# A change to a kernel

A Trainium2 kernel in Tile for eight cores. Each change is traced through the code before it is run; then its result is given, and at the end why.

## The inputs

From the reference program:

~~~python
kernel_name = 'mk_vit_tower_cls_d1_tok_img1024_r4_c0a0ec'
~~~

The reference program's inputs, by name, type and shape, before any split over the cores:

~~~text
x: bfloat16 [128, 3, 64, 64]
cls_tok: bfloat16 [1, 1, 256]
L0_tok_W: bfloat16 [256, 768]
L0_tok_b: bfloat16 [256]
L0_tok_pos_emb: bfloat16 [16, 256]
L0_attn_wq: bfloat16 [256, 256]
L0_attn_wk_a: bfloat16 [64, 256]
L0_attn_wk_b: bfloat16 [256, 64]
L0_attn_wv_a: bfloat16 [64, 256]
L0_attn_wv_b: bfloat16 [256, 64]
L0_attn_wo: bfloat16 [256, 256]
L0_ffn_Wq: bfloat16 [256, 1024]
L0_ffn_bq: bfloat16 [1024]
L0_ffn_Wk: bfloat16 [256, 1024]
L0_ffn_bk: bfloat16 [1024]
L0_ffn_Wv: bfloat16 [256, 1024]
L0_ffn_bv: bfloat16 [1024]
L0_ffn_Wr: bfloat16 [256, 16]
L0_ffn_br: bfloat16 [16]
L0_ffn_Wo: bfloat16 [256, 256]
L0_ffn_bo: bfloat16 [256]
~~~

## The kernel

This version passes the check below.

~~~python
import numpy as np
import ml_dtypes
import concourse.bass as bass
from concourse import mybir
BF = mybir.dt.bfloat16
F32 = mybir.dt.float32
HF = mybir.dt.float16
AF = mybir.ActivationFunctionType
OP = mybir.AluOpType
AX = mybir.AxisListType
ORDER = (
    "w_t.0 w_t.0 w_t.1 w_t.1 w_t.2 w_t.2 x_r.0 x_t.0 x_t.0 x_r.1 x_t.1 x_t.1 x_r.2 x_t.2 x_t.2 pt_b.0 "
    "pt_b.1 pt.0.0 pt.0.1 pt.0.2 pt.1.0 pt.1.1 pt.1.2 ms.0 ms.1 ms.2 ms.3 ms.4 ms.5 ms.6 ms.7 ms.8 ms.9 "
    "ln_hb.0.0 ln_j.0.0 w_kv w_kv w_kv ln_hb.1.0 ln_j.1.0 ln_sq.0.0 ln_sq.1.0 ln_var.0.0 ln_ln.0.0 w_kv2 "
    "w_kv2 w_q w_q ln_var.1.0 ln_exp.0.0 ln_ln.1.0 w_ab w_ab ln_x.0.0 ln_exp.1.0 p_k.0 p_k.0 p_q.0 p_q.0 "
    "ln_x.1.0 p_lat.0 p_lat.0 kb.0.0 kb.0.1 kb.0.2 kb.0.3 kb.0.4 kb.0.5 kb.0.6 kb.0.7 kb.0.8 lt8.0.0 "
    "lt8.0.1 prk.0 nat.0.0 nat.0.1 st_mm.0 p_q.1 p_q.1 p_k.1 p_k.1 p_lat.1 p_lat.1 mx.0.0 mx.0.0 mx.0.1 "
    "mx.0.1 a_mt.0 a_mt.0 a_fin.0 a_fin.0 a_fin.0 a_fin.0 lt8.1.0 lt8.1.1 prk.1 v_mm.0.0 v_ev.0.0 "
    "v_mm.0.1 v_mask.0.0 v_ev.0.1 v_mask.0.1 kb.1.0 kb.1.1 kb.1.2 kb.1.3 kb.1.4 kb.1.5 kb.1.6 kb.1.7 "
    "kb.1.8 v_mm.0.2 v_ev.0.2 v_mask.0.2 v_mm.0.3 v_mask.0.3 v_cls.0 v_cls.0 den.0 pcb.0 nat.1.0 nat.1.1 "
    "mx.1.0 mx.1.0 mx.1.1 mx.1.1 prv.0 den_ln.0 den_exp.0 pv.0 pv.0 on.0 st_mm.1 a_mt.1 a_mt.1 a_fin.1 "
    "a_fin.1 a_fin.1 a_fin.1 w_late w_late w_late w_bo a_wo.0 v_mm.1.0 v_mm.1.1 v_ev.1.0 v_mask.1.0 "
    "ln_hb.0.1 ln_j.0.1 v_ev.1.1 v_mask.1.1 v_mm.1.2 v_mm.1.3 v_cls.1 v_cls.1 ln_sq.0.1 ln_var.0.1 den.1 "
    "pcb.1 v_ev.1.2 v_mask.1.2 v_mask.1.3 ln_ln.0.1 prv.1 den_ln.1 ln_exp.0.1 den_exp.1 pv.1 pv.1 "
    "ln_x.0.1 on.1 a_wo.1 f_xs.0 qkv.0.0 qkv.0.0 ln_hb.1.1 ln_j.1.1 f_lg.0 f_lg.0 f_lg.0 f_lg.0 f_lg.0 "
    "f_lg.0 qkv.0.1 qkv.0.1 ln_sq.1.1 ln_var.1.1 qkv.0.2 qkv.0.2 ln_ln.1.1 f_dx.0 f_dx.0 f_dx.0 qkv.0.3 "
    "qkv.0.3 ln_exp.1.1 qkv.0.4 qkv.0.4 ln_x.1.1 qkv.0.5 qkv.0.5 qkv.0.6 qkv.0.6 f_xs.1 f_bsel.0 f_bsel.0 "
    "qkv.0.7 qkv.0.7 sel.0.1 f_lg.1 f_lg.1 f_lg.1 f_lg.1 f_lg.1 f_lg.1 sel.0.0 qkv.1.0 qkv.1.0 selb.0.1 "
    "selk.0.0 selk.0.1 selk.0.2 selk.0.3 qkv.1.1 qkv.1.1 selb.0.0 f_dx.1 f_dx.1 f_dx.1 sel.0.2 qkv.1.2 "
    "qkv.1.2 qkv.1.3 qkv.1.3 selb.0.2 s2.0 qkv.1.4 qkv.1.4 selvt.0 sm_a.0 sm_a.0 sm_a.0 qkv.1.5 qkv.1.5 "
    "f_bsel.1 f_bsel.1 qkv.1.6 qkv.1.6 qkv.1.7 qkv.1.7 sm_b.0 sm_b.0 sm_b.0 sm_b.0 ptz.0.0 ptz.0.1 "
    "ptz.0.2 ptz.0.3 w_fo w_fo sel.1.1 sel.1.0 selb.1.1 selk.1.0 selk.1.1 selk.1.2 selk.1.3 selb.1.0 "
    "f_hs.0 f_hb.0.0 f_hb.0.1 f_resid.0.0 f_resid.0.1 f_out.0 f_ob.0.0 f_ob.0.1 sel.1.2 selb.1.2 s2.1 "
    "f_y.0.0 f_ye.0.0 f_y.0.1 f_ye.0.1 snd.0 rcv.0 sm_a.1 sm_a.1 sm_a.1 selvt.1 f_hs.1 f_hb.1.0 f_hb.1.1 "
    "f_resid.1.0 f_resid.1.1 sm_b.1 sm_b.1 sm_b.1 sm_b.1 ptz.1.0 ptz.1.1 ptz.1.2 ptz.1.3 f_out.1 f_ob.1.0 "
    "f_ob.1.1 f_y.1.0 f_ye.1.0 f_y.1.1 f_ye.1.1 snd.1 snd.2 rcv.1 rcv.2 "
)
ENG = dict(kv.split("=") for kv in (
    "kb.0.6=a kb.0.7=a q.0=a lat.0=a vm.0.0=p vm.0.1=d vm.0.2=p vm.0.3=x qz.0.0=a qz.0.1=p kk.0.0=a "
    "kk.0.1=a ptz.0.3=a ob.0.1=a y.0.1=a dn.0.0=a dn.0.1=a dn.0.2=a dn.0.3=a dn.0.5=a dn.0.7=a kb.1.6=a "
    "kb.1.7=a q.1=a lat.1=a vm.1.0=p vm.1.1=d vm.1.2=p vm.1.3=x qz.1.0=a qz.1.1=p kk.1.0=a kk.1.1=a "
    "ptz.1.3=a ob.1.1=a y.1.1=a dn.1.0=a dn.1.1=a dn.1.2=a dn.1.3=a dn.1.5=a dn.1.7=a hbb.0.0=a hs.0=p "
    "lt8.0.0=p lt8.0.1=a prk.0=p w_t.0=a w_t.2=a x_t.1=a kb.0.5=p kk.0.2=p ptz.0.2=p hb.0.0=a w_late=a "
    "w_fo=a "
).split())
SLOTS = []
def input_shard_spec():
    return {"x": (("core_a", "core_b", "hbm"), None, None, None)}
def _consts():
    p = np.arange(128)
    cb = np.zeros((128, 816), np.float32)
    cb[:, 0:128] = (p[:, None] // 16) == (p[None, :] // 16)
    for c in range(2):
        cb[p, 128 + c * 128 + c * 8 + p // 16] = 1.0
        cb[c * 8 + p // 16, 384 + c * 128 + p] = 1.0
    cb[:, 657:665] = (p[:, None] % 8) == np.arange(8)[None, :]
    cb[:, 665:681] = 16 - np.arange(16)[None, :]
    cb[p // 64 * 64 + p % 8 * 8 + p // 8 % 8, 688 + p] = 1.0
    cf = np.zeros((128, 17), np.float32)
    cf[:, 0:8] = (p[:, None] // 16) == np.arange(8)[None, :]
    cf[:, 8:12] = (p[:, None] % 4) == np.arange(4)[None, :]
    cf[:, 12] = 16 - p // 8
    cf[:, 16] = 1e-5
    return cb.astype(ml_dtypes.bfloat16), cf
def kernel(tc, ins, outs):
    nc = tc.nc
    pe, dve, act, pool = nc.tensor, nc.vector, nc.scalar, nc.gpsimd
    cbn, cfn = _consts()
    T = 136
    HALVES = (0, 1)
    with (
        tc.tile_pool(name="s", bufs=1) as sp,
        tc.tile_pool(name="zp", bufs=1, space=bass.MemoryType.PSUM) as zp,
        tc.tile_pool(name="pp", bufs=1, space=bass.MemoryType.PSUM) as pp,
        tc.manual_schedule(engines={mybir.EngineType.PE, mybir.EngineType.Pool, mybir.EngineType.DVE, mybir.EngineType.Activation}),
    ):
        cnt = [0]
        def sb(shape, dt=BF, name=None):
            cnt[0] += 1
            return sp.tile(shape, dt, name=f"{name or 't'}_{cnt[0]}")
        def two(shape, dt=BF, name=None):
            return [sb(shape, dt, name) for _ in HALVES]
        nps = [0]
        def ps(shape, dt=F32):
            cnt[0] += 1
            i = nps[0]
            nps[0] += 1
            slot = SLOTS[i] if i < len(SLOTS) else i % 6
            return pp.tile(shape, dt, name=f"p{cnt[0]}", tag=f"w{slot}")
        def cp(key, out, in_):
            {"a": act.copy, "d": dve.tensor_copy, "p": pool.tensor_copy}[ENG.get(key, "d")](out, in_)
        def sc(key, out, in_, scalar):
            if ENG.get(key) == "p":
                pool.tensor_scalar(out=out, in0=in_, scalar1=scalar, scalar2=None, op0=OP.mult)
            elif ENG.get(key, "d") == "a":
                act.activation(out, in_, AF.Copy, scale=scalar)
            else:
                dve.tensor_scalar(out=out, in0=in_, scalar1=scalar, scalar2=None, op0=OP.mult)
        def mm(out, lhsT, rhs, start, stop=True):
            pe.matmul(out, lhsT=lhsT, rhs=rhs, start=start, stop=stop, skip_group_check=True)
        def bn(ap):
            return ap.rearrange("p c (b n) -> p c b n", n=17)
        z = [zp.tile([128, 2, 256], F32, name=f"z{s}") for s in HALVES]
        def warm(n):
            d = ps([128, 512])
            for _ in range(n):
                mm(d[:], wz[:, 0:128], wz[:], True)
        def fl(ap):
            return ap.rearrange("p a b -> p (a b)")
        act.preload_act_table_set("natural_log_exp_and_others")
        wz = sb([128, 512], BF, "wz")
        dve.memset(wz[:], 0.0)
        for _ in range(5):
            mm(z[1][:].rearrange("p a b -> p (a b)"), wz[:, 0:128], wz[:], True)
        pos18 = sb([128, 256], BF, "pos18")
        dve.memset(pos18[:], 0.0)
        R18 = sb([128, 17], BF, "R18")
        dve.memset(R18[:], 0.0)
        dve.memset(R18[0:16, :], 1.0)
        dve.memset(R18[32:33, 1:17], 1.0)
        dve.memset(R18[64:65, 0:1], 1.0)
        ident = sb([128, 128], BF, "ident")
        identh = sb([128, 128], HF, "identh")
        pool.memset(ident[:], 1.0)
        pool.affine_select(out=ident[:], in_=ident[:], pattern=[[-1, 128]], compare_op=OP.is_equal, fill=0.0,
                           base=0, channel_multiplier=1)
        pool.affine_select(out=R18[0:16, :], in_=R18[0:16, :], pattern=[[-1, 17]], compare_op=OP.is_equal, fill=0.0,
                           base=1, channel_multiplier=1)
        ident = ident[:]
        R18 = R18[:]
        cbd = nc.inline_tensor(cbn, name="const_bf")
        cfd = nc.inline_tensor(cfn, name="const_f32")
        cb = sb([128, 816], BF, "cb")
        cf = sb([128, 17], F32, "cf")
        xs = sb([128, 3, 512], BF, "xs")
        W = sb([128, 2, 768], BF, "W")
        x = ins["x"]
        wv_ = ins["L0_tok_W"][:, :].rearrange("(c p) f -> p c f", p=128)
        nc.sync.dma_start(out=W[:, :, 0:256], in_=wv_[:, :, 0:256])
        nc.scalar.dma_start(out=W[:, :, 256:768], in_=wv_[:, :, 256:768])
        for c in range(3):
            (nc.scalar if c == 1 else nc.sync).dma_start(
                out=xs[:, c, :], in_=x[:, c].rearrange("b (g i) w -> b g (i w)", g=8))
        nc.sync.dma_start(out=pos18[0:16, :], in_=ins["L0_tok_pos_emb"][:, :])
        nc.sync.dma_start(out=cf[:], in_=cfd[:, :])
        nc.gpsimd.dma_start(out=pos18[32:33, :], in_=ins["L0_tok_b"][:].unsqueeze(0))
        nc.gpsimd.dma_start(out=pos18[64:65, :], in_=ins["cls_tok"][0, :, :])
        wab = sb([128, 256], BF, "wab")
        nc.sync.dma_start(out=wab[0:64, :], in_=ins["L0_attn_wk_a"][:, :])
        nc.sync.dma_start(out=wab[64:128, :], in_=ins["L0_attn_wv_a"][:, :])
        wq = sb([128, 2, 256], BF, "wq")
        nc.sync.dma_start(out=wq[:], in_=ins["L0_attn_wq"][:, :].rearrange("(c p) f -> p c f", p=128))
        wkvb = sb([128, 2, 128], BF, "wkvb")
        nc.sync.dma_start(out=wkvb[:, :, 0:64], in_=ins["L0_attn_wk_b"][:, :].rearrange("(c p) f -> p c f", p=128))
        nc.sync.dma_start(out=wkvb[:, :, 64:128], in_=ins["L0_attn_wv_b"][:, :].rearrange("(c p) f -> p c f", p=128))
        nc.sync.dma_start(out=cb[:], in_=cbd[:, :])
        wo = sb([128, 2, 256], BF, "wo")
        nc.sync.dma_start(out=wo[:], in_=ins["L0_attn_wo"][:, :].rearrange("(c p) f -> p c f", p=128))
        wf_raw = []
        for n in ("q", "k", "v"):
            w = sb([128, 2, 1024], BF, "wf" + n)
            nc.sync.dma_start(out=w[:], in_=ins["L0_ffn_W" + n][:, :].rearrange("(c p) f -> p c f", p=128))
            wf_raw.append(w)
        wfo = sb([128, 2, 256], BF, "wfo")
        nc.sync.dma_start(out=wfo[:], in_=ins["L0_ffn_Wo"][:, :].rearrange("(c p) f -> p c f", p=128))
        bT = sb([128, 24], BF, "bT")
        for i, n in enumerate(("q", "k", "v")):
            nc.sync.dma_start(out=bT[:, 8 * i:8 * i + 8], in_=ins["L0_ffn_b" + n][:].rearrange("(p d) -> p d", d=8))
        wrb = sb([128, 2, 16], BF, "wrb")
        nc.sync.dma_start(out=wrb[:], in_=ins["L0_ffn_Wr"][:, :].rearrange("(c p) f -> p c f", p=128))
        brb = sb([128, 16], BF, "brb")
        pool.memset(brb[:], 0.0)
        nc.sync.dma_start(out=brb[0:1, :], in_=ins["L0_ffn_br"][:].unsqueeze(0))
        bob = sb([128, 2], BF, "bob")
        bof = sb([128, 2], F32, "bof")
        with nc.allow_non_contiguous_dma(reason="one bias vector"):
            nc.sync.dma_start(out=bob[:], in_=ins["L0_ffn_bo"][:].rearrange("(c p) -> p c", p=128))
        blk16 = cb[:, 0:128]
        BD = cb[:, 128:384].rearrange("p (c h) -> p c h", c=2)
        clsD = cb[:, 384:640].rearrange("p (c f) -> p c f", c=2)
        I8m = cb[:, 657:665]
        it16 = cb[:, 665:681]
        eps = cf[:, 16:17]
        oneJ = sb([128, 256], BF, "oneJ")
        negJ = sb([128, 128], BF, "negJ")
        pool.memset(oneJ[:], 1.0 / 256)
        pool.memset(negJ[:], -1.0 / 256)
        pool.tensor_copy(identh[:], ident)
        one1 = sb([128, 128], BF, "one1")
        pool.memset(one1[:], 1.0)
        c17 = sb([128, 8], BF, "c17")
        pool.memset(c17[:], 17.0)
        qk = two([128, 2, 2, T + 16], HF, "qk")
        Vp32 = two([128, 2, 8, 32], BF, "Vp32")
        P32 = two([128, 8, 32], BF, "P32")
        PTz = two([128, 8, 4, 17], BF, "PTz")
        for s in HALVES:
            dve.memset(qk[s][:, :, :, T:T + 16], 0.0)
        WT = sb([128, 6, 256], BF, "WT")
        xT = sb([128, 3, 2, 64, 4], BF, "xT")
        xr = sb([128, 3, 4, 8, 16], BF, "xr")
        def wm(i):
            for _ in range(i):
                mm(z[1][:].rearrange("p a b -> p (a b)"), wz[:, 0:128], wz[:], True)
        def w_t(c):
            tp = ps([128, 2, 256], BF)
            for k in range(2):
                for hc in range(2):
                    pe.transpose(tp[:, k, hc * 128:hc * 128 + 128], W[:, hc, (c * 2 + k) * 128:(c * 2 + k + 1) * 128], ident)
            yield
            cp(f"w_t.{c}", WT[:, c * 2:c * 2 + 2, :], tp[:])
        def x_r(c):
            (pool if ENG.get(f"xr.{c}") == "p" else dve).tensor_copy(
                xr[:, c], xs[:, c, :].rearrange("p (i w j) -> p w i j", i=8, w=4))
        def x_t(c):
            tp = ps([128, 4, 128], BF)
            for w_ in range(4):
                pe.transpose(tp[:, w_, :], xr[:, c, w_].rearrange("p i j -> p (i j)"), ident)
            yield
            cp(f"x_t.{c}", xT[:, c], tp[:].rearrange("p w (t h) -> p h t w", h=2))
        def pt_b(s):
            for hc in range(2):
                mm(z[s][:, hc, 0:T].rearrange("p (b n) -> p b n", n=17), pos18[:, hc * 128:hc * 128 + 128],
                   R18.unsqueeze(1).to_broadcast([128, 8, 17]), hc == 0)
        def pt(s, c):
            for ch in (c * 2, c * 2 + 1):
                for hc in range(2):
                    mm(z[s][:, hc, 0:T].rearrange("p (b n) -> p b n", n=17)[:, :, 1:17], WT[:, ch, hc * 128:hc * 128 + 128],
                       xT[:, c, ch % 2].rearrange("p (b g) w -> p b (g w)", g=4)[:, s * 8:s * 8 + 8], False)
        sqs = two([128, 2, T], BF, "sq")
        rstds = two([128, T], F32, "rstd")
        vars_ = [None, None]
        def ln_hb(s, k):
            cp(f"hb.{s}.{k}", (hb1, hb2)[k][s][:], z[s][:, :, 0:T])
        def ln_j(s, k):
            hb = (hb1, hb2)[k]
            for hc in range(2):
                for kc in range(2):
                    mm(z[s][:, hc, 0:T], negJ[:], hb[s][:, kc, :], False)
        def ln_sq(s, k):
            act.activation(sqs[s][:], z[s][:, :, 0:T], AF.Square)
        def ln_var(s, k):
            vars_[s] = ps([128, T])
            for kc in range(2):
                mm(vars_[s][:], oneJ[:, 0:128], sqs[s][:, kc, :], kc == 0, kc == 1)
        def ln_ln(s, k):
            act.activation(rstds[s][:], vars_[s][:], AF.Ln, bias=eps)
        def ln_exp(s, k):
            act.activation(rstds[s][:], rstds[s][:], AF.Exp, scale=-0.5)
        def ln_x(s, k):
            dve.tensor_tensor(out=(xn, xn2)[k][s][:], in0=z[s][:, :, 0:T], in1=rstds[s][:].unsqueeze(1).to_broadcast([128, 2, T]), op=OP.mult)
        hb1 = two([128, 2, T], BF, "hb1")
        xn = two([128, 2, T], HF, "xn")
        wabT = sb([128, 2, 128], BF, "wabT")
        woT = sb([128, 2, 256], BF, "woT")
        wqT = sb([128, 2, 256], BF, "wqT")
        wkT = sb([64, 2, 128], BF, "wkT")
        wkkT = sb([128, 2, 256], HF, "wkkT")
        wvT = sb([128, 2, 128], BF, "wvT")
        pool.memset(wvT[:], 0.0)
        wrf = sb([128, 2, 16], F32, "wrf")
        wfo2 = sb([128, 2, 256], BF, "wfo2")
        def w_ab():
            tp = ps([128, 2, 128], BF)
            for c in range(2):
                pe.transpose(tp[:, c, :], wab[:, c * 128:c * 128 + 128], ident)
            yield
            cp("w_ab", wabT[:], tp[:])
        def w_q():
            tp = ps([128, 2, 256], BF)
            for ic in range(2):
                for oc in range(2):
                    pe.transpose(tp[:, ic, oc * 128:oc * 128 + 128], wq[:, oc, ic * 128:ic * 128 + 128], ident)
            yield
            cp("w_q", wqT[:], tp[:])
        def w_kv():
            tp = ps([128, 2, 128], BF)
            for oc in range(2):
                pe.transpose(tp[:, oc, :], wkvb[:, oc, :], ident)
            yield
            dve.tensor_copy(wkT[:], tp[0:64])
            yield
            act.copy(wvT[64:128], tp[64:128])
        def w_kv2():
            tp = ps([128, 2, 256])
            for ic in range(2):
                mm(tp[:, ic, :], wab[0:64, ic * 128:ic * 128 + 128], fl(wkT[:]), ic == 0)
            yield
            cp("w_kv2", wkkT[:], tp[:])
        def w_late():
            tp = ps([128, 2, 256], BF)
            for c in range(2):
                for oc in range(2):
                    pe.transpose(tp[:, c, oc * 128:oc * 128 + 128], wo[:, oc, c * 128:c * 128 + 128], ident)
            yield
            cp("w_late", woT[:], tp[:])
            yield
            pool.tensor_copy(wrf[:], wrb[:])
        def w_bo():
            pool.tensor_copy(bof[:], bob[:])
        def w_fo():
            tp = ps([128, 2, 256])
            for c in range(2):
                mm(tp[:, c, :], cb[:, 688:816], wfo[:, c, :], c == 0)
            yield
            cp("w_fo", wfo2[:], tp[:])
        lat = two([128, T], HF, "lat")
        lat8 = two([128, 8, 8, 16], HF, "lat8")
        Kblk = two([128, 2, 8, 136], HF, "Kblk")
        prod = two([128, 2, T], HF, "prod")
        m = two([128, 2, 128], HF, "m")
        Vb = two([128, 8, 2, 128], HF, "Vb")
        vcls = two([128, 2, 8], F32, "vcls")
        mT = two([128, 8, 32], HF, "mT")
        Pt = two([128, 2, T], HF, "Pt")
        Pc = two([128, T], HF, "Pc")
        prodv = two([128, 2, T], HF, "prodv")
        rden = two([128, 2, T], F32, "rden")
        On = two([128, 2, T], HF, "On")
        stp = [None, None]
        def p_lat(s):
            tp = ps([128, T])
            for kc in range(2):
                mm(tp[:], wabT[:, kc, :], xn[s][:, kc, :], kc == 0, kc == 1)
            yield
            cp(f"lat.{s}", lat[s][:], tp[:])
        def p_q(s):
            tq = ps([128, 2, 256])
            for c in range(2):
                for kc in range(2):
                    mm(tq[:, c, 0:T], wqT[:, kc, c * 128:c * 128 + 128], xn[s][:, kc, :], c == 0 and kc == 0, kc == 1)
            yield
            cp(f"q.{s}", qk[s][:, 0, :, 0:T], tq[:, :, 0:T])
        def p_k(s):
            tk = ps([128, 2, 256])
            for c in range(2):
                for kc in range(2):
                    mm(tk[:, c, 0:T], wkkT[:, kc, c * 128:c * 128 + 128], xn[s][:, kc, :], c == 0 and kc == 0, kc == 1)
            yield
            cp(f"k.{s}", qk[s][:, 1, :, 0:T], tk[:, :, 0:T])
        def kb(s, h):
            kv = bn(qk[s][:, 1, :, 0:T])
            if h == 8:
                dve.tensor_tensor(out=Kblk[s][:, :, :, 128:136], in0=kv[:, :, :, 0:1].to_broadcast([128, 2, 8, 8]),
                                  in1=cf[:, 0:8].unsqueeze(1).unsqueeze(1).to_broadcast([128, 2, 8, 8]), op=OP.mult)
            else:
                sc(f"kb.{s}.{h}", Kblk[s][:, :, :, h * 16:h * 16 + 16], kv[:, :, :, 1:17], cf[:, h:h + 1])
        def lt8(s, g):
            lv = lat[s][:].rearrange("p (b n) -> p b n", n=17)[:, g * 4:g * 4 + 4, 1:17]
            cp(f"lt8.{s}.{g}", lat8[s][:, g * 4:g * 4 + 4], lv.unsqueeze(2).to_broadcast([128, 4, 8, 16]))
        def prk(s):
            kv = bn(qk[s][:, 1, :, 0:T])
            (pool if ENG.get(f"prk.{s}") == "p" else dve).tensor_tensor(
                out=bn(prod[s][:]), in0=bn(qk[s][:, 0, :, 0:T]),
                in1=kv[:, :, :, 0:1].to_broadcast([128, 2, 8, 17]), op=OP.mult)
        nats = {}
        def nat(s, g):
            nats[s, g] = ps([128, 272])
            for c in range(2):
                for b4 in range(4):
                    b = g * 4 + b4
                    mm(nats[s, g][32 * b4:32 * b4 + 32, c * 136:c * 136 + 136],
                       qk[s][:, 0, c, b * 17:b * 17 + 32], Kblk[s][:, c, b, :], c == 0, c == 1)
        def mx(s, g):
            nv = nats[s, g][:].rearrange("p (c f) -> p c f", c=2)
            mv = m[s][:, g, 0:16].rearrange("p (c h) -> p c h", c=2)
            dve.tensor_reduce(out=mv, in_=nv[:, :, 0:128].rearrange("p c (h k) -> p c h k", k=16), axis=AX.X, op=OP.max)
            yield
            dve.tensor_tensor(out=mv, in0=mv, in1=nv[:, :, 128:136], op=OP.max)
        def st_mm(s):
            st = ps([128, 2, 256])
            stp[s] = st
            for c in range(2):
                for b in range(8):
                    mm(st[:, c, b * 17:b * 17 + 17], Kblk[s][:, c, b, 0:128], qk[s][:, 0, c, b * 17:b * 17 + 17],
                       b == 0 and c == 0, False)
        def a_mt(s):
            mTp = ps([128, 2, 128], HF)
            for g in range(2):
                pe.transpose(mTp[:, g, :], m[s][:, g, :], identh[:])
            yield
            act.activation(mT[s][:].rearrange("p b n -> p (b n)"), mTp[:].rearrange("p g n -> p (g n)"), AF.Copy, scale=-1.0)
        def a_fin(s):
            mTv = mT[s][:, :, 0:17]
            st = stp[s]
            for c in range(2):
                mm(st[:, c, 0:T].rearrange("p (b n) -> p b n", n=17), clsD[:, c, :], mTv, False)
            yield
            act.activation(Pt[s][:], st[:, :, 0:T], AF.Exp, scale=0.25)
            sc = ps([128, T])
            yield
            for c in range(2):
                mm(sc[:], BD[:, c, :], prod[s][:, c, :], c == 0, False)
            mm(sc[:].rearrange("p (b n) -> p b n", n=17), ident, mTv, False)
            yield
            act.activation(Pc[s][:], sc[:], AF.Exp, scale=0.25)
        vps = {}
        vts = {}
        def v_mm(s, q):
            vps[s, q] = ps([128, 4, 128])
            for i in range(2):
                mm(vps[s, q][:, i * 2:i * 2 + 2, :], lat8[s][:, q * 2 + i].rearrange("p h k -> p (h k)"), wvT[:], i == 0)
        def v_ev(s, q):
            vts[s, q] = sb([128, 4, 128], HF)
            act.copy(vts[s, q][:], vps[s, q][:])
        def v_mask(s, q):
            e = ENG.get(f"vm.{s}.{q}", "p")
            (pool if e == "p" else dve).tensor_tensor(
                out=Vb[s][:, q * 2:q * 2 + 2].rearrange("p a b f -> p (a b) f"), in0=(vps if e == "x" else vts)[s, q][:],
                in1=blk16.unsqueeze(1).to_broadcast([128, 4, 128]), op=OP.mult)
        def v_cls(s):
            vcp = ps([128, 2, 8])
            for c in range(2):
                mm(vcp[:, c, :], wvT[:, c, :], lat[s][:, 0:T:17], c == 0)
            yield
            act.copy(vcls[s][:], vcp[:])
        dens = [None, None]
        pcbs = [None, None]
        ops = [None, None]
        def den(s):
            dens[s] = ps([128, 2, 256])
            for c in range(2):
                mm(dens[s][:, c, 0:T], blk16, Pt[s][:, c, :], c == 0, False)
                mm(dens[s][:, c, 0:T], clsD[:, c, :], Pc[s][:], False)
        def den_ln(s):
            act.activation(rden[s][:], dens[s][:, :, 0:T], AF.Ln)
        def den_exp(s):
            act.activation(rden[s][:], rden[s][:], AF.Exp, scale=-1.0)
        def pcb(s):
            pcbs[s] = ps([128, 2, 256])
            for c in range(2):
                mm(pcbs[s][:, c, 0:T], clsD[:, c, :], Pc[s][:], c == 0)
        def prv(s):
            dve.tensor_tensor(out=bn(prodv[s][:]), in0=bn(pcbs[s][:, :, 0:T]),
                              in1=vcls[s][:].unsqueeze(3).to_broadcast([128, 2, 8, 17]), op=OP.mult)
        def pv(s):
            ops[s] = ps([128, 2, 256])
            for c in range(2):
                for b in range(8):
                    mm(ops[s][:, c, b * 17:b * 17 + 17], Vb[s][:, b, c, :], Pt[s][:, c, b * 17:b * 17 + 17], b == 0 and c == 0, False)
            yield
            for c in range(2):
                mm(ops[s][:, c, 0:T], ident, prodv[s][:, c, :], False)
        def on(s):
            dve.tensor_tensor(out=On[s][:], in0=ops[s][:, :, 0:T], in1=rden[s][:], op=OP.mult)
        def a_wo(s):
            for hc in range(2):
                for c in range(2):
                    mm(z[s][:, hc, 0:T], woT[:, c, hc * 128:hc * 128 + 128], On[s][:, c, :], False)
        hb2 = two([128, 2, T], BF, "hb2")
        xn2 = two([128, 2, T], HF, "xn2")
        Sel = two([128, 8, 8, 4], BF, "Sel")
        Dn = two([128, 24, T], BF, "Dn")
        bsel = two([128, 2, 24], F32, "bsel")
        dv = two([128, 8, 4], BF, "dv")
        def qkv(s, jj):
            tp = ps([128, 3, T])
            for k in range(3):
                i, db = divmod(jj * 3 + k, 8)
                for kc in range(2):
                    mm(tp[:, k, :], wf_raw[i][:, kc, db::8], xn2[s][:, kc, :], k == 0 and kc == 0, kc == 1)
            yield
            cp(f"dn.{s}.{jj}", Dn[s][:, jj * 3:jj * 3 + 3, :], tp[:])
        xsum = two([128, 2, 8], F32, "xsum")
        def f_xs(s):
            dve.tensor_reduce(out=xsum[s][:], in_=bn(xn2[s][:]), axis=AX.X, op=OP.add)
        def f_lg(s):
            lgp = ps([8, 16])
            mm(lgp[:], c17[:], brb[:], True, False)
            for kc in range(2):
                mm(lgp[:], xsum[s][:, kc, :], wrf[:, kc, :], False, kc == 1)
            lg = sb([8, 16], F32, "lg")
            yield
            dve.tensor_copy(lg[:], lgp[:])
            mx_ = sb([8, 8], F32, "mx")
            yield
            dve.max(out=mx_[:], in_=lg[:])
            sel = sb([8, 16], F32, "sel")
            yield
            dve.scalar_tensor_tensor(out=sel[:], in0=lg[:], scalar=mx_[:, 3:4], in1=it16[0:8, :], op0=OP.is_ge, op1=OP.mult)
            vals = sb([8, 8], F32, "vals")
            yield
            dve.max(out=vals[:], in_=sel[:])
            yield
            dve.tensor_tensor(out=dv[s][0:8], in0=vals[:, 0:4].unsqueeze(1).to_broadcast([8, 8, 4]),
                              in1=ident[0:8, 0:8].unsqueeze(2).to_broadcast([8, 8, 4]), op=OP.mult)
        def f_dx(s):
            dxp = ps([128, 32])
            mm(dxp[:], one1[:], dv[s][:].rearrange("p b j -> p (b j)"), True)
            eq = sb([128, 8, 4], BF, "eq")
            yield
            dve.tensor_scalar(out=eq[:].rearrange("p b j -> p (b j)"), in0=dxp[:], scalar1=cf[:, 12:13], scalar2=None, op0=OP.is_equal)
            yield
            dve.tensor_tensor(out=Sel[s][:], in0=eq[:].unsqueeze(2).to_broadcast([128, 8, 8, 4]),
                              in1=I8m.unsqueeze(1).unsqueeze(3).to_broadcast([128, 8, 8, 4]), op=OP.mult)
        def f_bsel(s):
            bp = ps([128, 2, 24])
            for g in range(2):
                for b4 in range(4):
                    mm(bp[32 * b4:32 * b4 + 32, g, :], Sel[s][:, g * 4 + b4].rearrange("p d j -> p (d j)"), bT[:], g == 0)
            yield
            act.copy(bsel[s][:], bp[:])
        yps = [None, None]
        def f_resid(s, g):
            if g == 0:
                yps[s] = [z[s][0:68, 0, :], z[s][0:68, 1, :]]
            elif s == 1:
                yps[s][1] = ps([68, 256])[:]
            if True:
                tk = slice(g * 68, g * 68 + 68)
                yv = yps[s][g]
                mm(yv, hs[s][:, tk], oneJ[:], g == 0 or s == 1, False)
                for kc in range(2):
                    mm(yv[:, kc * 128:kc * 128 + 128], hb2b[s][:, kc, tk], ident, False, False)
        hs = two([128, T], BF, "hs")
        hb2b = two([128, 2, T], BF, "hb2b")
        def f_hs(s):
            (pool if ENG.get(f"hs.{s}") == "p" else dve).tensor_tensor(out=hs[s][:], in0=hb1[s][:, 0, :], in1=hb1[s][:, 1, :], op=OP.add)
        def f_hb(s, kc):
            e = ENG.get(f"hbb.{s}.{kc}")
            if e == "a":
                act.activation(hb2b[s][:, kc, :], hb2[s][:, kc, :], AF.Identity, bias=bof[:, kc:kc + 1])
            else:
                (pool if e == "p" else dve).tensor_scalar(
                    out=hb2b[s][:, kc, :], in0=hb2[s][:, kc, :], scalar1=bof[:, kc:kc + 1], scalar2=None, op0=OP.add)
        Kb = two([128, 2, 8, 4, 17], BF, "Kb")
        Kc = two([128, 2, 8, 17], BF, "Kc")
        Qc = two([128, 288], BF, "Qc")
        for s in HALVES:
            dve.memset(Qc[s][:, 272:288], 0.0)
        Vs = two([128, 2, 8, 32], BF, "Vs")
        Ob = two([128, 2, T], BF, "Ob")
        Y = two([68, 2, 256], BF, "Y")
        sps = {}
        def sel(s, i):
            sps[s, i] = ps([128, 2, 8, 17])
            for g in range(2):
                for b4 in range(4):
                    b = g * 4 + b4
                    mm(sps[s, i][32 * b4:32 * b4 + 32, g], Sel[s][:, b].rearrange("p d j -> p (d j)"),
                       Dn[s][:, i * 8:i * 8 + 8, b * 17:b * 17 + 17], g == 0)
        def selb(s, i):
            dst = (Qc[s][:, 0:272].rearrange("p (g a n) -> p g a n", g=2, a=8), Kc[s][:], Vp32[s][:, :, :, 0:17])[i]
            dve.tensor_tensor(out=dst, in0=sps[s, i][:], in1=bsel[s][:, :, i * 8:i * 8 + 8].unsqueeze(3).to_broadcast([128, 2, 8, 17]), op=OP.add)
        def selk(s, j):
            sc(f"kk.{s}.{j}", Kb[s][:, :, :, j, :], Kc[s][:], cf[:, 8 + j:9 + j])
        def selvt(s):
            dve.transpose(out=Vs[s][:].rearrange("p g a d -> p (g a d)"), in_=Vp32[s][:].rearrange("p g a k -> p (g a k)"))
        s2s = [None, None]
        m2 = two([128, 8], F32, "m2")
        e2 = two([128, 8, 17], F32, "e2")
        s1 = two([128, 8], F32, "s1")
        PT = two([128, 8, 32], BF, "PT")
        def s2(s):
            s2s[s] = ps([128, 8, 17])
            for g in range(2):
                for db in range(8):
                    for b4 in range(4):
                        r = slice(32 * b4, 32 * b4 + 32)
                        o = (g * 8 + db) * 17
                        mm(s2s[s][r, g * 4:g * 4 + 4, :], Qc[s][r, o:o + 32], Kb[s][r, g, db], g == 0 and db == 0, db == 7)
        def sm_a(s):
            dve.tensor_reduce(out=m2[s][:], in_=s2s[s][:], axis=AX.X, op=OP.max)
            yield
            dve.tensor_tensor(out=e2[s][:], in0=s2s[s][:], in1=m2[s][:].unsqueeze(2).to_broadcast([128, 8, 17]), op=OP.subtract)
            yield
            act.activation(e2[s][:], e2[s][:], AF.Exp, scale=0.125)
        def sm_b(s):
            dve.tensor_reduce(out=s1[s][:], in_=e2[s][:], axis=AX.X, op=OP.add)
            yield
            dve.reciprocal(out=s1[s][:], in_=s1[s][:])
            yield
            dve.tensor_tensor(out=P32[s][:, :, 0:17], in0=e2[s][:], in1=s1[s][:].unsqueeze(2).to_broadcast([128, 8, 17]), op=OP.mult)
            yield
            dve.transpose(out=PT[s][:].rearrange("p a q -> p (a q)"), in_=P32[s][:].rearrange("p a k -> p (a k)"))
        def ptz(s, q):
            r = slice(32 * q, 32 * q + 32)
            cp(f"ptz.{s}.{q}", PTz[s][r, :, q, :], PT[s][r, :, 0:17])
        ots = {}
        def f_out(s):
            ot = [ps([128, T]) for _ in range(2)]
            for g in range(2):
                for j in range(4):
                    mm(ot[j // 2][64 * (j % 2):64 * (j % 2) + 64, g * 68:g * 68 + 68],
                       Vs[s][:, g].rearrange("p a f -> p (a f)")[:, j::4], PTz[s][:, g * 4 + j].rearrange("p b q -> p (b q)"),
                       g == 0)
            ots[s] = ot
        def f_ob(s, j):
            cp(f"ob.{s}.{j}", Ob[s][:, j, :], ots[s][j][:])
        def f_y(s, g):
            if True:
                for jp in range(2):
                    mm(yps[s][g], Ob[s][:, jp, g * 68:g * 68 + 68], wfo2[:, jp, :], False, jp == 1)
        def f_ye(s, j):
            cp(f"y.{s}.{j}", Y[s][:, j, :], yps[s][j])
        fills = [(t[s][:], 0.0) for s in HALVES for t in (m, Vp32, P32, PTz, dv)]
        def ms(i):
            pool.memset(*fills[i])
        pieces = ((0, 0, 2), (1, 0, 1), (1, 1, 1))
        every = [sb([68, 8, 256 * n], BF, "every") for _, _, n in pieces]
        ov = outs[0].rearrange("b n d -> (b n) d").rearrange("(r s g p) d -> s g p r d", r=8, s=2, g=2)
        with tc.collective(replica_groups=[list(range(8))], shared_outs=[e[:] for e in every], sems=3) as cc:
            def snd(i):
                s, g, n = pieces[i]
                cc.remote_dma_broadcast_einops(every[i][:], Y[s][:, g:g + n, :].rearrange("p g f -> p (g f)"),
                                               remote_sem=cc.sems[i], repeat="R p f -> S p R f")
            def rcv(i):
                s, g, n = pieces[i]
                cc.wait_inc(cc.sems[i], 16, acquire=[every[i][:]])
                for k in range(n):
                    (nc.scalar if i == 2 else nc.sync).dma_start(
                        out=ov[s, g + k], in_=every[i][:, :, k * 256:k * 256 + 256])
            fns = dict(locals())
            live = {}
            for tok in ORDER.split():
                if tok not in live:
                    f = tok.split(".")
                    live[tok] = fns[f[0]](*[int(v) for v in f[1:]])
                    if live[tok] is None:
                        continue
                next(live[tok], None)
~~~

## The check

Each version is built for the chip and then run in the instruction-level simulator with its race detector on. The run must end, and the outputs must be finite and agree with the reference within bounds. A version can fail by a data race, a semaphore race, a deadlock, NaN or inf, wrong values, a read of memory that it has not written, or a refusal by the build. The simulator fills memory that was never written with NaN and refuses most reads of bytes that still belong to an earlier tile. Tile gives a tile its slot at its first write; tiles of one tag take their slots in the order in which the code first writes them, while other ready work may be reordered; a deadlock over slots is found when the kernel is built.

## Change 1, to the kernel above

~~~diff
--- before.py
+++ after.py
@@ -10,30 +10,29 @@
 AX = mybir.AxisListType
 ORDER = (
     "w_t.0 w_t.0 w_t.1 w_t.1 w_t.2 w_t.2 x_r.0 x_t.0 x_t.0 x_r.1 x_t.1 x_t.1 x_r.2 x_t.2 x_t.2 pt_b.0 "
-    "pt_b.1 pt.0.0 pt.0.1 pt.0.2 pt.1.0 pt.1.1 pt.1.2 ms.0 ms.1 ms.2 ms.3 ms.4 ms.5 ms.6 ms.7 ms.8 ms.9 "
-    "ln_hb.0.0 ln_j.0.0 w_kv w_kv w_kv ln_hb.1.0 ln_j.1.0 ln_sq.0.0 ln_sq.1.0 ln_var.0.0 ln_ln.0.0 w_kv2 "
-    "w_kv2 w_q w_q ln_var.1.0 ln_exp.0.0 ln_ln.1.0 w_ab w_ab ln_x.0.0 ln_exp.1.0 p_k.0 p_k.0 p_q.0 p_q.0 "
-    "ln_x.1.0 p_lat.0 p_lat.0 kb.0.0 kb.0.1 kb.0.2 kb.0.3 kb.0.4 kb.0.5 kb.0.6 kb.0.7 kb.0.8 lt8.0.0 "
-    "lt8.0.1 prk.0 nat.0.0 nat.0.1 st_mm.0 p_q.1 p_q.1 p_k.1 p_k.1 p_lat.1 p_lat.1 mx.0.0 mx.0.0 mx.0.1 "
-    "mx.0.1 a_mt.0 a_mt.0 a_fin.0 a_fin.0 a_fin.0 a_fin.0 lt8.1.0 lt8.1.1 prk.1 v_mm.0.0 v_ev.0.0 "
-    "v_mm.0.1 v_mask.0.0 v_ev.0.1 v_mask.0.1 kb.1.0 kb.1.1 kb.1.2 kb.1.3 kb.1.4 kb.1.5 kb.1.6 kb.1.7 "
-    "kb.1.8 v_mm.0.2 v_ev.0.2 v_mask.0.2 v_mm.0.3 v_mask.0.3 v_cls.0 v_cls.0 den.0 pcb.0 nat.1.0 nat.1.1 "
-    "mx.1.0 mx.1.0 mx.1.1 mx.1.1 prv.0 den_ln.0 den_exp.0 pv.0 pv.0 on.0 st_mm.1 a_mt.1 a_mt.1 a_fin.1 "
-    "a_fin.1 a_fin.1 a_fin.1 w_late w_late w_late w_bo a_wo.0 v_mm.1.0 v_mm.1.1 v_ev.1.0 v_mask.1.0 "
-    "ln_hb.0.1 ln_j.0.1 v_ev.1.1 v_mask.1.1 v_mm.1.2 v_mm.1.3 v_cls.1 v_cls.1 ln_sq.0.1 ln_var.0.1 den.1 "
-    "pcb.1 v_ev.1.2 v_mask.1.2 v_mask.1.3 ln_ln.0.1 prv.1 den_ln.1 ln_exp.0.1 den_exp.1 pv.1 pv.1 "
-    "ln_x.0.1 on.1 a_wo.1 f_xs.0 qkv.0.0 qkv.0.0 ln_hb.1.1 ln_j.1.1 f_lg.0 f_lg.0 f_lg.0 f_lg.0 f_lg.0 "
-    "f_lg.0 qkv.0.1 qkv.0.1 ln_sq.1.1 ln_var.1.1 qkv.0.2 qkv.0.2 ln_ln.1.1 f_dx.0 f_dx.0 f_dx.0 qkv.0.3 "
-    "qkv.0.3 ln_exp.1.1 qkv.0.4 qkv.0.4 ln_x.1.1 qkv.0.5 qkv.0.5 qkv.0.6 qkv.0.6 f_xs.1 f_bsel.0 f_bsel.0 "
-    "qkv.0.7 qkv.0.7 sel.0.1 f_lg.1 f_lg.1 f_lg.1 f_lg.1 f_lg.1 f_lg.1 sel.0.0 qkv.1.0 qkv.1.0 selb.0.1 "
-    "selk.0.0 selk.0.1 selk.0.2 selk.0.3 qkv.1.1 qkv.1.1 selb.0.0 f_dx.1 f_dx.1 f_dx.1 sel.0.2 qkv.1.2 "
-    "qkv.1.2 qkv.1.3 qkv.1.3 selb.0.2 s2.0 qkv.1.4 qkv.1.4 selvt.0 sm_a.0 sm_a.0 sm_a.0 qkv.1.5 qkv.1.5 "
-    "f_bsel.1 f_bsel.1 qkv.1.6 qkv.1.6 qkv.1.7 qkv.1.7 sm_b.0 sm_b.0 sm_b.0 sm_b.0 ptz.0.0 ptz.0.1 "
-    "ptz.0.2 ptz.0.3 w_fo w_fo sel.1.1 sel.1.0 selb.1.1 selk.1.0 selk.1.1 selk.1.2 selk.1.3 selb.1.0 "
-    "f_hs.0 f_hb.0.0 f_hb.0.1 f_resid.0.0 f_resid.0.1 f_out.0 f_ob.0.0 f_ob.0.1 sel.1.2 selb.1.2 s2.1 "
-    "f_y.0.0 f_ye.0.0 f_y.0.1 f_ye.0.1 snd.0 rcv.0 sm_a.1 sm_a.1 sm_a.1 selvt.1 f_hs.1 f_hb.1.0 f_hb.1.1 "
-    "f_resid.1.0 f_resid.1.1 sm_b.1 sm_b.1 sm_b.1 sm_b.1 ptz.1.0 ptz.1.1 ptz.1.2 ptz.1.3 f_out.1 f_ob.1.0 "
-    "f_ob.1.1 f_y.1.0 f_ye.1.0 f_y.1.1 f_ye.1.1 snd.1 snd.2 rcv.1 rcv.2 "
+    "pt_b.1 pt.0.0 pt.0.1 pt.0.2 pt.1.0 pt.1.1 pt.1.2 ms.0 ms.1 ms.2 ms.3 ms.4 ms.5 ms.6 ms.7 ln_hb.0.0 "
+    "ln_j.0.0 w_kv w_kv w_kv ln_hb.1.0 ln_j.1.0 ln_sq.0.0 ln_sq.1.0 ln_var.0.0 ln_ln.0.0 w_kv2 w_kv2 w_q "
+    "w_q ln_var.1.0 ln_exp.0.0 ln_ln.1.0 w_ab w_ab ln_x.0.0 ln_exp.1.0 p_k.0 p_k.0 p_q.0 p_q.0 ln_x.1.0 "
+    "p_lat.0 p_lat.0 kb.0.0 kb.0.1 kb.0.2 kb.0.3 kb.0.4 kb.0.5 kb.0.6 kb.0.7 kb.0.8 lt8.0.0 lt8.0.1 prk.0 "
+    "nat.0.0 nat.0.1 st_mm.0 p_q.1 p_q.1 p_k.1 p_k.1 p_lat.1 p_lat.1 mx.0.0 mx.0.0 mx.0.1 mx.0.1 a_mt.0 "
+    "a_mt.0 a_fin.0 a_fin.0 a_fin.0 a_fin.0 lt8.1.0 lt8.1.1 prk.1 v_mm.0.0 v_ev.0.0 v_mm.0.1 v_mask.0.0 "
+    "v_ev.0.1 v_mask.0.1 kb.1.0 kb.1.1 kb.1.2 kb.1.3 kb.1.4 kb.1.5 kb.1.6 kb.1.7 kb.1.8 v_mm.0.2 v_ev.0.2 "
+    "v_mask.0.2 v_mm.0.3 v_mask.0.3 v_cls.0 v_cls.0 den.0 pcb.0 nat.1.0 nat.1.1 mx.1.0 mx.1.0 mx.1.1 "
+    "mx.1.1 prv.0 den_ln.0 den_exp.0 pv.0 pv.0 on.0 st_mm.1 a_mt.1 a_mt.1 a_fin.1 a_fin.1 a_fin.1 a_fin.1 "
+    "w_late w_late w_late w_bo a_wo.0 v_mm.1.0 v_mm.1.1 v_ev.1.0 v_mask.1.0 ln_hb.0.1 ln_j.0.1 v_ev.1.1 "
+    "v_mask.1.1 v_mm.1.2 v_mm.1.3 v_cls.1 v_cls.1 ln_sq.0.1 ln_var.0.1 den.1 pcb.1 v_ev.1.2 v_mask.1.2 "
+    "v_mask.1.3 ln_ln.0.1 prv.1 den_ln.1 ln_exp.0.1 den_exp.1 pv.1 pv.1 ln_x.0.1 on.1 a_wo.1 f_xs.0 "
+    "qkv.0.0 qkv.0.0 ln_hb.1.1 ln_j.1.1 f_lg.0 f_lg.0 f_lg.0 f_lg.0 f_lg.0 f_lg.0 qkv.0.1 qkv.0.1 "
+    "ln_sq.1.1 ln_var.1.1 qkv.0.2 qkv.0.2 ln_ln.1.1 f_dx.0 f_dx.0 f_dx.0 qkv.0.3 qkv.0.3 ln_exp.1.1 "
+    "qkv.0.4 qkv.0.4 ln_x.1.1 qkv.0.5 qkv.0.5 qkv.0.6 qkv.0.6 f_xs.1 f_bsel.0 f_bsel.0 qkv.0.7 qkv.0.7 "
+    "sel.0.1 f_lg.1 f_lg.1 f_lg.1 f_lg.1 f_lg.1 f_lg.1 sel.0.0 qkv.1.0 qkv.1.0 selb.0.1 selk.0.0 selk.0.1 "
+    "selk.0.2 selk.0.3 qkv.1.1 qkv.1.1 selb.0.0 f_dx.1 f_dx.1 f_dx.1 sel.0.2 qkv.1.2 qkv.1.2 qkv.1.3 "
+    "qkv.1.3 selb.0.2 s2.0 qkv.1.4 qkv.1.4 selvt.0 sm_a.0 sm_a.0 sm_a.0 qkv.1.5 qkv.1.5 f_bsel.1 f_bsel.1 "
+    "qkv.1.6 qkv.1.6 qkv.1.7 qkv.1.7 sm_b.0 sm_b.0 sm_b.0 sm_b.0 w_fo w_fo sel.1.1 sel.1.0 selb.1.1 "
+    "selk.1.0 selk.1.1 selk.1.2 selk.1.3 selb.1.0 f_hs.0 f_hb.0.0 f_hb.0.1 f_resid.0.0 f_resid.0.1 "
+    "f_out.0 f_ob.0.0 f_ob.0.1 sel.1.2 selb.1.2 s2.1 f_y.0.0 f_ye.0.0 f_y.0.1 f_ye.0.1 snd.0 rcv.0 sm_a.1 "
+    "sm_a.1 sm_a.1 selvt.1 f_hs.1 f_hb.1.0 f_hb.1.1 f_resid.1.0 f_resid.1.1 sm_b.1 sm_b.1 sm_b.1 sm_b.1 "
+    "f_out.1 f_ob.1.0 f_ob.1.1 f_y.1.0 f_ye.1.0 f_y.1.1 f_ye.1.1 snd.1 snd.2 rcv.1 rcv.2 "
 )
 ENG = dict(kv.split("=") for kv in (
     "kb.0.6=a kb.0.7=a q.0=a lat.0=a vm.0.0=p vm.0.1=d vm.0.2=p vm.0.3=x qz.0.0=a qz.0.1=p kk.0.0=a "
@@ -193,7 +192,6 @@
         qk = two([128, 2, 2, T + 16], HF, "qk")
         Vp32 = two([128, 2, 8, 32], BF, "Vp32")
         P32 = two([128, 8, 32], BF, "P32")
-        PTz = two([128, 8, 4, 17], BF, "PTz")
         for s in HALVES:
             dve.memset(qk[s][:, :, :, T:T + 16], 0.0)
         WT = sb([128, 6, 256], BF, "WT")
@@ -573,17 +571,16 @@
             dve.tensor_tensor(out=P32[s][:, :, 0:17], in0=e2[s][:], in1=s1[s][:].unsqueeze(2).to_broadcast([128, 8, 17]), op=OP.mult)
             yield
             dve.transpose(out=PT[s][:].rearrange("p a q -> p (a q)"), in_=P32[s][:].rearrange("p a k -> p (a k)"))
-        def ptz(s, q):
-            r = slice(32 * q, 32 * q + 32)
-            cp(f"ptz.{s}.{q}", PTz[s][r, :, q, :], PT[s][r, :, 0:17])
         ots = {}
         def f_out(s):
             ot = [ps([128, T]) for _ in range(2)]
             for g in range(2):
                 for j in range(4):
-                    mm(ot[j // 2][64 * (j % 2):64 * (j % 2) + 64, g * 68:g * 68 + 68],
-                       Vs[s][:, g].rearrange("p a f -> p (a f)")[:, j::4], PTz[s][:, g * 4 + j].rearrange("p b q -> p (b q)"),
-                       g == 0)
+                    for b4 in range(4):
+                        r = slice(32 * b4, 32 * b4 + 32)
+                        o = g * 68 + b4 * 17
+                        mm(ot[j // 2][64 * (j % 2):64 * (j % 2) + 64, o:o + 17],
+                           Vs[s][r, g].rearrange("p a f -> p (a f)")[:, j::4], PT[s][r, g * 4 + j, 0:17], g == 0 and b4 == 0)
             ots[s] = ot
         def f_ob(s, j):
             cp(f"ob.{s}.{j}", Ob[s][:, j, :], ots[s][j][:])
@@ -593,7 +590,7 @@
                     mm(yps[s][g], Ob[s][:, jp, g * 68:g * 68 + 68], wfo2[:, jp, :], False, jp == 1)
         def f_ye(s, j):
             cp(f"y.{s}.{j}", Y[s][:, j, :], yps[s][j])
-        fills = [(t[s][:], 0.0) for s in HALVES for t in (m, Vp32, P32, PTz, dv)]
+        fills = [(t[s][:], 0.0) for s in HALVES for t in (m, Vp32, P32, dv)]
         def ms(i):
             pool.memset(*fills[i])
         pieces = ((0, 0, 2), (1, 0, 1), (1, 1, 1))
~~~

### Trace

1. Hunks in order.
 - `ORDER`: the tokens `ms.8`, `ms.9` and all eight `ptz.s.q` go; the text is reflowed.
 - The SBUF pair `PTz` `[128, 8, 4, 17]` BF goes.
 - `ptz` goes. In `f_out` the one matmul per `(g, j)` becomes four over `b4`, with operands `Vs[s][r, g]` and `PT[s][r, g*4+j, 0:17]`, output columns `o:o+17`, and start `g == 0 and b4 == 0`. It touches the two `w*` PSUM tiles in `ot`.
 - `fills` loses `PTz`.

2. Is any token left without its function, or any function without its tokens? `fills` is now 2 × 4 = 8 entries: m, Vp32, P32, dv for half 0 at indices 0 to 3, and for half 1 at 4 to 7. `ms.0` to `ms.7` reach all eight. `ms.8` would have been out of range, but it is gone. `ptz.*` keys stay in `ENG` but nothing looks them up. No name `PTz` remains in the printed code. The other tokens read in the same sequence: after `sm_b.0` ×4 comes `w_fo`, and after `sm_b.1` ×4 comes `f_out.1`.

3. Do the removed copies carry a wait? Tile derives the semaphores from tile accesses, so no explicit wait goes with them. PE now depends directly on the `dve.transpose` that writes `PT[s]`, the last stage of `sm_b`. For s=0 the four `sm_b.0` tokens precede `f_out.0`, and `selvt.0` precedes too. For s=1, `selvt.1` and `sm_b.1` ×4 precede `f_out.1`. The writers come first.

4. Are all bytes of the new reads written? `PT[s]` is written whole, 256 columns on 128 partitions, by the transpose of `P32[s]`. `P32` columns 17 to 31 are zero from `ms.2` and `ms.6`, and columns 0 to 16 come from `sm_b`. `Vs[s]` is written whole from `Vp32`, whose pad is zeroed by `ms.1` and `ms.5`. Row k = 17..31 of each 32-block of `PT` is therefore zero and finite on both sides of the product.

5. Are the values the same? Formerly `PTz[r, :, q, :] = PT[r, :, 0:17]` with zeros elsewhere, so column `q*17+n` of the product summed over the 32 partitions of block q only. Now block b4 goes to columns `g*68 + b4*17 + n`.
 - g=0, j=0, b4=0: rows 0:32, columns 0:17.
 - g=0, j=2, b4=3: rows 96:128, `ot[1]` partitions 0:64, columns 51:68.
 - g=1, j=3, b4=3: `PT[96:128, 7, 0:17]`, `ot[1]` partitions 64:128, columns 119:136.
 The columns tile 0:136 on all 128 partitions. The arithmetic matches the dense form.

6. Do the start flags hold? For j=0, the b4=0, g=0 matmul clears the written bits of its bank over partitions 0:64, that is quadrants 0 and 1. b4=1..3 and g=1 write disjoint columns with clear bits, so they overwrite. For j=1 the start clears quadrants 2 and 3 only. j=2 and j=3 do the same in the second bank. No start clears another live group: g=1 has no start. The bits are right if the writes land in turn.

7. Are operands legal? lhsT is `[32, 64]` with column stride 4 (`j::4` of 256 gives 64), and rhs is `[32, 17]`. Both start at partition 32·b4 and agree. The output starts at partition 0 or 64. Start 96 with 32 rows is already used by `s2`, and 64-partition output at 64 by the old `f_out`. The Trainium skill does not say that a 32-row by 64-column tile is refused; its TensorE page says row and column tiling compose at 32-strips. Both operands are BF.

8. What do K=32 operands do to the array? The operand's start partition fixes the row group: b4=0,1,2,3 land in row tiles 0, 32, 64, 96. The old matmul had K=128, spanning all row groups, so no two such matmuls could run beside each other. The new four are in four distinct row tiles, and the skill's TensorE page says matmuls in distinct row groups run concurrently, starting about 4 ns apart.

9. Where do these four write? For g=0, j=0 all four write `ot[0][0:64, ...]`, columns 0:17, 17:34, 34:51, 51:68. `ot[0]` is one `[128, 136]` fp32 tile, 544 bytes, in one bank. So four row tiles write the same bank in the same quadrants 0 and 1, back to back. The same recurs for every j and g; the last trip is g=1, j=3 in quadrants 2 and 3 of `ot[1]`.

10. Does anything order them? They are on one queue, in program order, and matmuls complete in that order. But the skill's PSUM page says different row tiles cannot access one bank at the same time, that the ISA does not prevent it and software must synchronise. Measured, two such writes into one bank × quadrant raise a collision, at four or more columns with an error. Here each writes 17 columns. Tile gives two TensorE instructions queue order only, with no wait, and row tiles are the stated exception. No wait or other instruction sits between the `mm` calls in the loop. `tc.manual_schedule` names PE, which adds no semaphore between them.

11. Is `s2`, which also uses row tiles, the same thing? There `r` slices the output too: `s2s[s][r, ...]` puts row tile 32·b4 in quadrant b4. The four concurrent writers sit in different quadrants of the bank, and successive `db` trips of one b4 reuse the same row tile. So `s2` never has two row tiles in one bank × quadrant. `nat` and `sel` have K=128. `f_out` is new in this respect.

12. Neighbours: the next matmuls after `f_out.0` are `sel.1.2` into another slot tag, and `f_ob` reads `ots` after PE through Tile's dependency. The number of `ps` calls is unchanged, so the `i % 6` rotation is unchanged. Space shrinks.

13. Weighing: names, fills, values, bits and initialisation all close. The remaining fault is in `f_out`: unordered writes of row tiles 0, 32, 64, 96 into the same bank and quadrants, present on every schedule since the calls are adjacent. The race detector is expected to report it as a PSUM bank conflict at `f_out.0`. What stays uncertain is whether the check models row-tile concurrency, and a build refusal of the tile shape is a lesser possibility.

Verdict before the run: it fails with a data race (chance of passing: 24 in 100).

### Result

The version failed with a data race.

~~~text
concourse.bass_interp.WorkerRaceCondition: Worker process crashed during simulation: 1 (exit code 1), 2 (exit code 1), 3 (exit code 1), 4 (exit code 1), 5 (exit code 1), 6 (exit code 1), 7 (exit code 1), 8 (exit code 1)
Worker 1 raised bass_rust.PsumBankConflict: PSUM bank conflict (core 0): PE WRITE(p211_1040) and the earlier PE WRITE(p211_1040) both use PSUM bank 6, partitions 0-31, and nothing orders them: the earlier instruction is PE instruction #1000 and engine PE is only synchronized with PE instructions through #986. PSUM collision: two Tensor Engine matmuls from different row tiles (stationary operands at SBUF partitions 0 and 32, tiling mode 32x64) write the same PSUM bank quadrant (partitions 0-63 and 0-63) without ordering. The PE array runs different row tiles of one tiling mode concurrently; on  [cut]
Prior Instruction I-1042 :  PE Matmult out=[dt.float32@p211_1040_set:[[136, 64], [1, 17]]] in=[dt.bfloat16@PT_114_272_set:[[256, 32], [1, 17]], dt.bfloat16@Vs_102_260_set:[[512, 32], [4, 64]]] start_tensor_calc=True stop_tensor_calc=True tile_size=(32, 64) tile_position=(0, 0) ldweights=False  layer=timed_kernel
Current Instruction I-1043 :  PE Matmult out=[dt.float32@p211_1040_set+17:[[136, 64], [1, 17]]] in=[dt.bfloat16@PT_114_272_set+8192:[[256, 32], [1, 17]], dt.bfloat16@Vs_102_260_set+16384:[[512, 32], [4, 64]]] start_tensor_calc=False stop_tensor_calc=True tile_size=(32, 64) tile_position=(32, 0) ldweights=False  layer=timed_kernel
Prior Instruction Traceback:
File "kernel.py", line 615, in kernel
live[tok] = fns[f[0]](*[int(v) for v in f[1:]])
File "kernel.py", line 582, in f_out
mm(ot[j // 2][64 * (j % 2):64 * (j % 2) + 64, o:o + 17],
File "kernel.py", line 99, in mm
pe.matmul(out, lhsT=lhsT, rhs=rhs, start=start, stop=stop, skip_group_check=
~~~

## Trying a fix

Steps 9 and 10 found it: I-1042 at tile_position (0, 0) and I-1043 at (32, 0) write `p211_1040` columns 0:17 and 17:34 in bank 6, unordered. A repair needs a bank per row tile: four `ot` tiles by `b4`, with starts and `f_ob` matching.

~~~diff
--- before.py
+++ after.py
@@ -574,15 +574,15 @@
         ots = {}
         def f_out(s):
-            ot = [ps([128, T]) for _ in range(2)]
+            ot = [ps([128, 2, 2, 17]) for _ in range(4)]
             for g in range(2):
                 for j in range(4):
                     for b4 in range(4):
                         r = slice(32 * b4, 32 * b4 + 32)
-                        o = g * 68 + b4 * 17
-                        mm(ot[j // 2][64 * (j % 2):64 * (j % 2) + 64, o:o + 17],
-                           Vs[s][r, g].rearrange("p a f -> p (a f)")[:, j::4], PT[s][r, g * 4 + j, 0:17], g == 0 and b4 == 0)
+                        mm(ot[b4][64 * (j % 2):64 * (j % 2) + 64, j // 2, g, :],
+                           Vs[s][r, g].rearrange("p a f -> p (a f)")[:, j::4], PT[s][r, g * 4 + j, 0:17], g == 0 and j < 2)
             ots[s] = ot
         def f_ob(s, j):
-            cp(f"ob.{s}.{j}", Ob[s][:, j, :], ots[s][j][:])
+            for b4 in (2 * j, 2 * j + 1):
+                cp(f"ob.{s}.{j}", Ob[s][:].rearrange("p j (g b n) -> p j g b n", g=2, b=4)[:, :, :, b4, :], ots[s][b4][:])
         def f_y(s, g):
             if True:
~~~

Each bank now has one row tile, and starts at g=0, j=0 and j=1 clear separate quadrant pairs. Both `f_ob` calls precede `f_y` and fill all of `Ob`. Each `f_out` takes four of six slots. Counting from `w_fo` as 0: A is 3 to 6, `sel.1.2` 7, `s2.1` 8, the residual 9, B 10 to 13; every occupant six earlier is read beforehand. A shape refusal or a hidden value fault remains a small risk. Chance of passing: 90 in 100.

The patched version passed the check.

The pass confirms the four-bank layout, its start flags, the four strided copies into `Ob` and the slot rotation under the check; the patched version was not run on a chip. The paragraph before the patch says that a repair needs a bank per row tile; that is too strict, since row tiles that are ordered by more than the queue, or that write different quadrants, may share a bank. The patch cures the fault without added waits and keeps `PTz` and `ptz` out. It gives up PSUM room and copy count: each `f_out` holds four of the six `w` slots instead of two, and `f_ob` makes four smaller copies per half instead of two. Among the printed lines, `s2` needs no mending.

## Why change 1 failed

The deciding rule is on the Trainium skill's PSUM page: different row tiles of one tiling mode may not write one bank and quadrant unordered, and queue order does not suffice. Before the change, each `(g, j)` was one matmul over all 128 partitions, and the zeros of `PTz` separated the blocks.

A chip would be harmed: that page records error 1004 at four or more fp32 columns, and 17 are written here. This kernel was not run on a chip.

The trace in hindsight. The trace's verdict was right. Steps 8 to 10 decided it: row groups at 0, 32, 64 and 96, one 544-byte tile in one bank, and no wait between the `mm` calls.

One clause of step 8 is false: that no two of the old matmuls could run beside each other. They span all row groups, but those of j = 0 and j = 1 write partitions 0:64 and 64:128, so they sit in different column tiles and can run together. That is allowed, because their quadrants differ; the verdict does not rest on the clause.

Step 11's "never" holds: `s2` slices the output with the same `r`, so row tile b4 stays in quadrant b4.

The first result settles both doubts of step 13: the checker models row-tile concurrency, and the build accepted the shape, printed as `tile_size=(32, 64)`. Counting the `sb` calls makes `Vs_102` and `PT_114` the tiles of half 0, which places the conflict in `f_out.0`, as step 13 expected. The patched version keeps that shape and passes, so 32-row contractions from `PT` were sound once each row tile had its own bank.

To carry over. When one full-height matmul is split into several over slices of the contraction partitions, check whether their outputs share a PSUM bank and quadrant: different row tiles of one tiling mode there need ordering beyond the TensorE queue, even for disjoint columns, or separate banks or quadrants.
